# A change to a kernel

A Trainium2 kernel in Tile for eight cores. Each change is traced through the code before it is run; then its result is given, and at the end why.

## The inputs

From the reference program:

~~~python
kernel_name = 'mk_vit_tower_d1_tok_img256_4c2545'
~~~

The reference program's inputs, by name, type and shape, before any split over the cores:

~~~text
x: bfloat16 [16, 3, 512, 512]
L0_tok_W: bfloat16 [256, 768]
L0_tok_b: bfloat16 [256]
L0_attn_w_qkv: bfloat16 [256, 768]
L0_attn_w_out: bfloat16 [256, 256]
L0_attn_b_out: bfloat16 [256]
L0_attn_kan_a: bfloat16 [256]
L0_attn_kan_b: bfloat16 [256]
L0_ffn_sW1: bfloat16 [256, 256]
L0_ffn_sb1: bfloat16 [256]
L0_ffn_sW2: bfloat16 [256, 128]
L0_ffn_sb2: bfloat16 [128]
L0_ffn_sW3: bfloat16 [128, 256]
L0_ffn_sb3: bfloat16 [256]
L0_ffn_eW1: bfloat16 [4, 256, 128]
L0_ffn_eb1: bfloat16 [4, 128]
L0_ffn_eW2: bfloat16 [4, 128, 64]
L0_ffn_eb2: bfloat16 [4, 64]
L0_ffn_eW3: bfloat16 [4, 64, 256]
L0_ffn_eb3: bfloat16 [4, 256]
L0_ffn_gW: bfloat16 [256, 4]
L0_ffn_gb: bfloat16 [4]
~~~

## The kernel

This version passes the check below. Parts that the changes do not touch are left out, as marked.

~~~python
import itertools
from collections import deque
import numpy as np
import ml_dtypes
import concourse.tile as tile
from concourse import bass, mybir
from concourse.kernels.custom_comms.mesh import tile_mesh_allgather_device
F32 = mybir.dt.float32
BF16 = mybir.dt.bfloat16
F16 = mybir.dt.float16
I16 = mybir.dt.int16
I32 = mybir.dt.int32
ACTF = mybir.ActivationFunctionType
ALU = mybir.AluOpType
AX = mybir.AxisListType
PSUM = bass.MemoryType.PSUM
NTOK = 1024
CW = 512
CSC = 65536.0 / (4.0 * np.pi)
WSC = 16.0
MR = 1.5 * 2.0**23 * 2048.0
SINSC = float(2.0 * np.pi / 65536.0 * (1.0 - 1e-6))
PSC = 32.0 ** -0.5
EPS = 1e-5
def input_shard_spec():
    return {"x": (("core_a", "core_b", "hbm"), None, None, None)}
def _consts():
# ... lines 28 to 69 left out
    tri = np.tile((np.arange(4)[None, :] < np.arange(4)[:, None]).astype(np.float32).reshape(1, 16), (128, 4))
    mask = np.concatenate([mask.reshape(128, 32), isl, tri], axis=1)
    blk = np.zeros((128, 128), np.float32)
# ... lines 73 to 80 left out
class K:
    def __init__(self, tc, ins, out, dev):
        self.tc, self.nc, self.ins, self.out, self.dev = tc, tc.nc, ins, out, dev
        self.lag = deque()
    def pa(self):
        return self.psa.tile([128, 1024], F32, name="pa")
    def pd(self):
        return self.psd.tile([128, 512], F32, name="pd")
    def mm(self, out, lhsT, rhs, start, stop):
        for ct in range(lhsT.shape[-1] // 32):
            c = slice(32 * ct, 32 * ct + 32)
            self.nc.tensor.matmul(out[c], lhsT=lhsT[:, c], rhs=rhs, start=start, stop=stop,
                                  tile_position=(0, 32 * ct), skip_group_check=True)
    def pump(self, n=1):
        for _ in range(n):
            if self.lag:
                self.lag.popleft()()
    def setup(self):
        nc, ins, C = self.nc, self.ins, self.const
        cs = _consts()
        shapes = dict(ident=BF16, mag=F16, ru=F16, rv=F16, rr=BF16, mask=F32, rep=BF16, sel=BF16, blk=BF16)
        self.t = t = {n: C.tile(list(cs[n].shape), d, name="c_" + n) for n, d in shapes.items()}
        def table(n, eng):
            eng.dma_start(out=t[n][:], in_=nc.inline_tensor(cs[n], name="tab_" + n)[:, :])
        wn, wq = [v[:].rearrange("p a b -> p (a b)")[:, 0:1536].rearrange("p (t k) -> p t k", t=2) for v in self.vt]
        tokb = C.tile([128, 2], BF16, name="tokb")
        ab = C.tile([16, 2, 8, 2], BF16, name="ab")
        self.ones256 = C.tile([128, 128], BF16, name="ones256")
# ... lines 109 to 129 left out
        for _ in range(9):
            nc.tensor.matmul(pw[:], lhsT=self.ones256[:], rhs=warm, start=True, stop=True)
        self.wt = C.tile([96, 8, 2, 128], BF16, name="wt")
        idn = self.id3[:, 0, 0:128]
        wn2 = self.kT[1][:].rearrange("p a b -> p (a b)")[:, 0:1536].rearrange("p (t x i r) -> p t x i r", t=2, x=8, i=2)
        for et, cp in ((0, nc.vector.tensor_copy), (1, nc.scalar.copy)):
            cp(wn2[:, et, :, :, :], wn[:, et, :].rearrange("p (r x i) -> p x i r", x=8, i=2))
        for q in range(2):
            ps = self.pd()
            pb = ps[0:96, :].bitcast(BF16).rearrange("p (x t f) -> p x t f", x=4, t=2)
            for x in range(4):
                for et in range(2):
                    src = wn2[:, et, 4 * q + x, :, :].rearrange("p i r -> p (i r)")
                    nc.tensor.transpose(pb[:, x, et, :], src, idn)
            nc.vector.tensor_copy(self.wt[:, 4 * q:4 * q + 2, :, :], pb[:, 0:2, :, :])
            nc.scalar.copy(self.wt[:, 4 * q + 2:4 * q + 4, :, :], pb[:, 2:4, :, :])
        for _ in range(8):
            nc.tensor.matmul(pw[:], lhsT=self.ones256[:], rhs=warm, start=True, stop=True)
        self.tokb = C.tile([128, 2], F32, name="f_tokb")
        nc.vector.tensor_copy(self.tokb[:], tokb[:])
        self.epst = C.tile([128, 1], F32, name="epst")
        nc.vector.memset(self.epst[:], EPS)
        self.lncs = C.tile([128, 1], F32, name="lncs")
        nc.vector.memset(self.lncs[:], float(np.log(CSC / WSC)))
        self.row4096 = C.tile([128, 512], F16, name="row4096")
        nc.vector.memset(self.row4096[:], 4096.0)
        o = self.ones128 = C.tile([128, 128], BF16, name="ones128")
        nc.vector.memset(o[:], 1.0)
        self.ones32, self.onesr, self.onesr16 = o[:, 0:32], o[0:1, :], o[0:16, :]
        self.wq = C.tile([128, 2, 256], F16, name="wq")
        self.wkd = C.tile([128, 2, 4, 2, 2, 32], F16, name="wkd")
        self.wk = C.tile([128, 2, 256], F16, name="wk")
        self.wv = C.tile([128, 2, 256], F16, name="wv")
        self.wks = C.tile([128, 2, 2, 4, 3, 4, 8], F16, name="wks")
        nc.vector.memset(self.wks[:], 0.0)
        self.wq_in = wq
        self.ab = ab
    def scale_k(self):
        nc, wq = self.nc, self.wq_in
        for et in range(2):
            for tt in range(2):
                src = wq[:, et, 256 + 128 * tt:256 + 128 * tt + 128].rearrange("p (j s r) -> p j s r", j=4, s=4)
                for x in range(2):
                    nc.vector.tensor_scalar_mul(self.wks[:, et, tt, :, x, :, :].rearrange("p s j r -> p j s r"), src, WSC)
    def scale_rest(self):
        nc, wq = self.nc, self.wq_in
        for et in range(2):
            for m in range(2):
                nc.vector.tensor_scalar_mul(
                    self.wkd[:, et, :, :, m, :].rearrange("p h j d -> p (h j) d"),
                    wq[:, et, 256:512].rearrange("p (h d) -> p h d", d=32), WSC)
        for et in range(2):
            for tt in range(2):
                src = wq[:, et, 256 + 128 * tt:256 + 128 * tt + 128].rearrange("p (j s r) -> p j s r", j=4, s=4)
                nc.vector.tensor_scalar_mul(
                    self.wk[:, et, 128 * tt:128 * tt + 128].rearrange("p (s j r) -> p j s r", s=4, j=4), src, -WSC)
            nc.vector.tensor_scalar_mul(self.wv[:, et, :], wq[:, et, 512:768], WSC)
            nc.vector.tensor_scalar_mul(self.wq[:, et, :], wq[:, et, 0:256], WSC)
    def setup2(self):
        nc, ins, C = self.nc, self.ins, self.const
        todo = []
        def vec(name, pat, shape):
            b = C.tile(shape, BF16, name="b_" + name)
            nc.gpsimd.dma_start(out=b[:], in_=pat)
            f = C.tile(shape, F32, name="f_" + name)
            todo.append((f, b))
            return f
        def wload(name, pat, shape):
            b = C.tile(shape, BF16, name="w_" + name)
            nc.gpsimd.dma_start(out=b[:], in_=pat)
            return b
        nc.gpsimd.dma_start(out=self.t["blk"][:], in_=nc.inline_tensor(_consts()["blk"], name="tab_blk")[:, :])
        nc.gpsimd.dma_start(out=self.t["sel"][:], in_=nc.inline_tensor(_consts()["sel"], name="tab_sel")[:, :])
        self.wo = wload("wo", ins["L0_attn_w_out"][:, :].rearrange("(t p) k -> p t k", p=128), [128, 2, 256])
        with nc.allow_non_contiguous_dma("small bias vectors"):
            self.bout = vec("bout", ins["L0_attn_b_out"][:].rearrange("(t p) -> p t", p=128), [128, 2])
            self.sb1 = vec("sb1", ins["L0_ffn_sb1"][:].rearrange("(t p) -> p t", p=128), [128, 2])
            self.sb2 = vec("sb2", ins["L0_ffn_sb2"][:].rearrange("(t p) -> p t", p=128), [128, 1])
            self.eb1 = vec("eb1", ins["L0_ffn_eb1"][:, :].rearrange("e p -> p e"), [128, 4])
            self.eb2 = vec("eb2", ins["L0_ffn_eb2"][:, :].rearrange("(r e) f -> (e f) r", e=2), [128, 2])
        self.sw1 = wload("sw1", ins["L0_ffn_sW1"][:, :].rearrange("(t p) k -> p t k", p=128), [128, 2, 256])
        self.sw2 = wload("sw2", ins["L0_ffn_sW2"][:, :].rearrange("(t p) k -> p t k", p=128), [128, 2, 128])
        self.sw3 = wload("sw3", ins["L0_ffn_sW3"][:, :], [128, 256])
        self.ew1 = C.tile([128, 4, 2, 128], BF16, name="ew1")
        self.ew2 = C.tile([128, 4, 64], BF16, name="ew2")
        self.ew3 = C.tile([128, 2, 256], BF16, name="ew3")
        for e in range(4):
            nc.gpsimd.dma_start(out=self.ew1[:, e, :, :], in_=ins["L0_ffn_eW1"][e, :, :].rearrange("(t p) k -> p t k", p=128))
            nc.gpsimd.dma_start(out=self.ew2[:, e, :], in_=ins["L0_ffn_eW2"][e, :, :])
            nc.gpsimd.dma_start(out=self.ew3[64 * (e % 2):64 * (e % 2) + 64, e // 2, :], in_=ins["L0_ffn_eW3"][e, :, :])
        self.gw = wload("gw", ins["L0_ffn_gW"][:, :].rearrange("(t p) k -> p t k", p=128), [128, 2, 4])
        self.gb = wload("gb", ins["L0_ffn_gb"][:].rearrange("(o k) -> o k", o=1), [1, 4])
        self.b3 = C.tile([5, 256], BF16, name="b3")
        nc.gpsimd.dma_start(out=self.b3[0:4, :], in_=ins["L0_ffn_eb3"][:, :])
        nc.gpsimd.dma_start(out=self.b3[4:5, :], in_=ins["L0_ffn_sb3"][:].rearrange("(o k) -> o k", o=1))
        for f, b in todo:
            nc.gpsimd.tensor_copy(f[:], b[:])
    def kan_weights(self):
        nc, ab, C, W = self.nc, self.ab, self.const, self.const
        if True:
            aa = W.tile([16, 2, 16], F32, name="aa")
            abf = ab[:].rearrange("p n q r -> p (n q r)")
            nc.vector.scalar_tensor_tensor(aa[:].rearrange("p n w -> p (n w)"), abf, -1.0, abf, ALU.mult, ALU.max)
            mn = W.tile([16, 16], F32, name="mn")
            nc.vector.tensor_tensor(mn[:], aa[:, 0, :], aa[:, 1, :], ALU.min)
            nc.vector.tensor_tensor(aa[:, 0, :], aa[:, 0, :], aa[:, 1, :], ALU.max)
            nc.vector.scalar_tensor_tensor(mn[:], mn[:], 0.41422, aa[:, 0, :], ALU.mult, ALU.add)
            nc.vector.tensor_reduce(aa[:, 1, 0:1], mn[:], AX.X, ALU.add)
            kb = W.tile([16, 1], BF16, name="kb")
            nc.vector.tensor_scalar_mul(kb[:], aa[:, 1, 0:1], 1.03 * PSC)
            fr = W.tile([16, 2, 2, 8], F32, name="fr")
            nc.vector.tensor_tensor(fr[:, 0, :, :], ab[:, :, :, 1], ab[:, :, :, 0], ALU.add)
            nc.vector.tensor_tensor(fr[:, 1, :, :], ab[:, :, :, 1], ab[:, :, :, 0], ALU.subtract)
            fq = W.tile([16, 2, 2, 2, 4], F32, name="fq")
            for b in range(4):
                hi, lo = fr[:, :, :, 4 + b], fr[:, :, :, 3 - b]
                nc.vector.tensor_tensor(fq[:, :, 0, :, b], hi, lo, ALU.add)
                nc.vector.tensor_tensor(fq[:, :, 1, :, b], hi, lo, ALU.subtract)
            gc = W.tile([16, 2, 2, 2, 4], BF16, name="gc")
            for tA in range(2):
                for tC in range(2):
                    for tB in range(2):
                        n = tA + tB + tC
                        x = 1 if n % 2 == 0 else 0
                        nc.vector.tensor_scalar_mul(gc[:, tA, tC, tB, :], fq[:, tC, tB, x, :], 1.0 if n < 2 else -1.0)
            yield
            ps = self.pd()
            nc.tensor.matmul(ps[:, 0:1], lhsT=self.onesr16[:], rhs=kb[:], start=True, stop=True)
            self.kb = C.tile([128, 1], F32, name="kbound")
            nc.vector.tensor_copy(self.kb[:], ps[:, 0:1])
            ps = self.pd()
            for tA in range(2):
                nc.tensor.matmul(ps[:, 0:16], lhsT=self.t["rep"][:, 128 * tA:128 * tA + 128],
                                 rhs=gc[:, tA, :, :, :].rearrange("p c b q -> p (c b q)"),
                                 start=(tA == 0), stop=(tA == 1))
            self.wT = C.tile([128, 2, 32], BF16, name="wT")
            mk = self.t["mask"][:, 0:32].rearrange("p (g v) -> p g v", g=4)
            for m in range(2):
                src = ps[:, 8 * m:8 * m + 8].rearrange("p (o v) -> p o v", o=1).to_broadcast([128, 4, 8])
                nc.vector.tensor_tensor(self.wT[:, m, :].rearrange("p (g v) -> p g v", g=4), mk, src, ALU.mult)
    def load_x(self, b, c, engs):
        xt = self.big.tile([128, 16, 512], BF16, name="big")
        x = self.ins["x"]
        n = 0
        for ch in range(3):
            src = x[b, ch, 256 * c:256 * c + 256, :].rearrange("(n y) w -> y n w", y=16)
            for r, w in ((16 * ch, 0), (48 + 16 * ch, 1)):
                engs[n % len(engs)].dma_start(out=xt[r:r + 16, :, 0:512 - w], in_=src[:, :, w:])
                n += 1
        self.xt[b, c] = xt
    def embed(self, b, c, hb=None):
        nc = self.nc
        xt = self.xt[b, c]
        sl = slice(CW * c, CW * c + CW)
        for et in range(2):
            ps = self.pd()
            for i in range(8):
                self.mm(ps[:].rearrange("p (n w) -> p n w", n=16), self.wt[:, i, et, :],
                        xt[0:96, :, :].rearrange("p n (w x) -> p n w x", x=16)[:, :, :, 2 * i], i == 0, i == 7)
                yield
            if hb is not None:
                nc.scalar.activation(hb[:, et, :], ps[:], ACTF.Identity, bias=self.tokb[:, et:et + 1])
            nc.vector.tensor_scalar_add(self.h[b][:, et, sl], ps[:], self.tokb[:, et:et + 1])
        yield
    def ln(self, h, hb, n, bias, fast, have=False):
        nc, wk = self.nc, self.work
        if not have:
            if fast:
                nc.scalar.copy(hb, h)
                yield
            else:
                nc.gpsimd.tensor_copy(hb, h)
                yield
                yield
            yield
        pm = self.pd()
        for et in range(2):
            self.mm(pm[:, 0:n], self.ones256[:], hb[:, et, :], et == 0, et == 1)
        hc = wk.tile([128, 2, CW], F32, name="hc")
        sq = wk.tile([128, 2, CW], BF16, name="sq")
        for et in range(2):
            nc.vector.tensor_tensor(hc[:, et, 0:n], h[:, et, :], pm[:, 0:n], ALU.subtract)
            if fast:
                nc.scalar.activation(sq[:, et, 0:n], hc[:, et, 0:n], ACTF.Square)
            else:
                nc.vector.tensor_tensor(sq[:, et, 0:n], hc[:, et, 0:n], hc[:, et, 0:n], ALU.mult)
        for _ in range(4):
            yield
        pv = self.pd()
        for et in range(2):
            self.mm(pv[:, 0:n], self.ones256[:], sq[:, et, 0:n], et == 0, et == 1)
        yield
        lv = wk.tile([128, CW], F32, name="lv")
        nc.scalar.activation(lv[:, 0:n], pv[:, 0:n], ACTF.Ln, bias=self.epst[:])
        rs = lv
        if bias is None:
            nc.scalar.activation(rs[:, 0:n], lv[:, 0:n], ACTF.Exp, scale=-0.5)
        else:
            nc.scalar.activation(rs[:, 0:n], lv[:, 0:n], ACTF.Exp, scale=-0.5, bias=bias[:])
        yield
        self.lnout = hc, rs
    def ln1(self, b, c, fast, hb=None):
        nc, wk = self.nc, self.work
        sl = slice(CW * c, CW * c + CW)
        have = hb is not None
        if not have:
            hb = wk.tile([128, 2, CW], BF16, name="hb", bufs=2)
        yield from self.ln(self.h[b][:, :, sl], hb[:], CW, self.lncs, fast, have)
        hc, rs = self.lnout
        xn = wk.tile([128, 2, CW], F16, name="xn", bufs=2)
        for et in range(2):
            nc.vector.tensor_tensor(xn[:, et, :], hc[:, et, :], rs[:], ALU.mult)
        self.xn[b, c] = xn
        yield
    def kproj_direct(self, b, c):
        nc, wk = self.nc, self.work
        sl = slice(CW * c, CW * c + CW)
        xn = self.xn[b, c]
        ck = self.t["mag"][:, 256:352]
        for t in range(2):
            for s in range(4):
                ps = self.pd()
                for et in range(2):
                    self.mm(ps[0:96, :], self.wks[:, et, t, s, :, :, :].rearrange("p x j r -> p (x j r)"), xn[:, et, :], et == 0, False)
                    yield
                self.mm(ps[0:96, :], ck, self.row4096[:], False, True)
                y = ps[0:96, :].bitcast(I16).rearrange("p (n s) -> p n s", s=2)[:, :, 0]
                hi = wk.tile([128, CW], F16, name="hi", bufs=2)
                nc.vector.tensor_scalar(hi[0:96, :], y, MR, MR, ALU.add, ALU.subtract)
                nc.vector.scalar_tensor_tensor(self.ys[t][0:96, s, sl], y, self.isl[0:96, 0:1], hi[0:96, :], ALU.mult, ALU.subtract)
                yield
    def kproj(self, b, c, fast):
        nc, wk = self.nc, self.work
        sl = slice(CW * c, CW * c + CW)
        xn = self.xn[b, c]
        engs = [nc.sync, nc.gpsimd] if fast else [nc.sync]
        n = 0
        for t in range(2):
            ps = self.pd()
            for et in range(2):
                self.mm(ps[:], self.wk[:, et, 128 * t:128 * t + 128], xn[:, et, :], et == 0, False)
                yield
            self.mm(ps[:], self.t["mag"][:, 0:128], self.row4096[:], False, True)
            y = ps[:].bitcast(I16).rearrange("p (n s) -> p n s", s=2)[:, :, 0]
            hi = wk.tile([128, CW], F16, name="hi", bufs=2)
            lo = wk.tile([128, CW], F16, name="lo", bufs=2)
            nc.vector.tensor_scalar(hi[:], y, MR, MR, ALU.add, ALU.subtract)
            nc.vector.tensor_tensor(lo[:], hi[:], y, ALU.subtract)
            ys = self.ys[t]
            for s in range(4):
                for x, q in ((0, hi), (1, lo)):
                    engs[n % len(engs)].dma_start(out=ys[32 * x:32 * x + 32, s, sl], in_=q[32 * s:32 * s + 32, :])
                    n += 1
            yield
    def qv(self, b, c, fast):
        nc = self.nc
        sl = slice(CW * c, CW * c + CW)
        xn = self.xn[b, c]
        for t in range(2):
            ps = self.pd()
            for et in range(2):
                self.mm(ps[:], self.wq[:, et, 128 * t:128 * t + 128], xn[:, et, :], et == 0, et == 1)
                yield
            qc = self.work.tile([128, CW], BF16, name="qc", bufs=4)
            nc.vector.tensor_scalar_mul(qc[:], ps[:], 1.0 / CSC)
            qa = self.work.tile([128, CW], BF16, name="qa")
            nc.vector.tensor_scalar(qa[:].bitcast(I16), qc[:].bitcast(I16), 0x7FFF, None, ALU.bitwise_and)
            for j in range(4):
                for m in range(2):
                    r = 64 * (j % 2) + 32 * m
                    nc.sync.dma_start(out=self.qz[b][r:r + 32, 4 * t + j, sl], in_=qc[32 * j:32 * j + 32, :])
            yield
            ps = self.pd()
            self.mm(ps[:], self.t["blk"][:], qa[:], True, True)
            nc.vector.tensor_reduce(self.fl[b][:, 2 * c + t:2 * c + t + 1], ps[:], AX.X, ALU.max)
            yield
        for p2 in range(2):
            ps = self.pd()
            for i in range(2):
                kt = 2 * p2 + i
                for et in range(2):
                    self.mm(ps[:, 256 * i:256 * i + 256], xn[:, et, 128 * kt:128 * kt + 128], self.wv[:, et, :], i == 0 and et == 0, et == 1)
                yield
            nc.vector.tensor_scalar_mul(self.vt[b][:, 4 * c + 2 * p2:4 * c + 2 * p2 + 2, :], ps[:].rearrange("p (i f) -> p i f", i=2), 1.0 / CSC)
            yield
    def mc(self, b, c):
        nc = self.nc
        sl = slice(CW * c, CW * c + CW)
        xn = self.xn[b, c]
        for hp2 in range(2):
            pc = self.pa()
            for i in range(2):
                hp = 2 * hp2 + i
                o = pc[:, CW * i:CW * i + CW]
                for et in range(2):
                    self.mm(o, self.wkd[:, et, hp, :, :, :].rearrange("p j m d -> p (j m d)"), xn[:, et, :], et == 0, False)
                self.mm(o, self.t["mag"][:, 128:256], self.row4096[:], False, True)
            y = pc[:].bitcast(I16).rearrange("p (h n s) -> p h n s", h=2, s=2)[:, :, :, 0]
            nc.scalar.activation(self.kT[b][:, 2 * hp2:2 * hp2 + 2, sl], y, ACTF.Sin, scale=SINSC)
            self.pump()
            yield
    def sin_tile(self, pp, name, bufs):
        o = self.uvp.tile([128, 2, CW], BF16, name=name, bufs=bufs)
        y = pp[:].bitcast(I16).rearrange("p (h n s) -> p h n s", h=2, s=2)[:, :, :, 0]
        self.nc.scalar.activation(o[:], y, ACTF.Sin, scale=SINSC)
        return o
    def kan(self, b):
        nc = self.nc
        ru = self.t["ru"][:].rearrange("p (j k f) -> p j k f", j=4, k=2)
        rv = self.t["rv"][:].rearrange("p (j f) -> p j f", j=4)
        rr = self.t["rr"][:].rearrange("p (s f) -> p s f", s=2)
        def T(P, st, g, jj, m):
            v, u = st["v"], st["u"]
            Tt = self.pd()
            for sp in range(2):
                for k in range(2):
                    q = 64 * sp + 32 * k
                    nc.tensor.matmul(Tt[q:q + 32, :], lhsT=self.wT[:, m, :], rhs=u[sp, k][:, jj, :],
                                     start=True, stop=True, tile_position=(0, q))
            z = self.zp.tile([128, CW], BF16, name="z")
            nc.vector.tensor_tensor(z[:], Tt[:], v[:, jj, :], ALU.mult)
            st["z", jj, m] = z
        def R(blk, st, g, hp, sl):
            if g == 0:
                blk["P"] = self.pd()
            P = blk["P"]
            for jj in range(2):
                for m in range(2):
                    q = 32 * (2 * jj + m)
                    nc.tensor.matmul(P[q:q + 32, :], lhsT=rr[:, g, :], rhs=st["z", jj, m][:],
                                     start=(g == 0), stop=(g == 1), tile_position=(0, q), skip_group_check=True)
            if g == 1:
                nc.vector.tensor_tensor(self.kT[b][:, hp, sl], P[:], self.kT[b][:, hp, sl], ALU.mult)
        for c in range(2):
            sl = slice(CW * c, CW * c + CW)
            for hp in range(4):
                t, j0 = hp // 2, 2 * (hp % 2)
                ys = self.ys[t]
                blk = {}
                for g in range(2):
                    st = {"u": {}}
                    for x in range(5):
                        pp = self.pa()
                        sp, k = divmod(max(x - 1, 0), 2)
                        for jj in range(2):
                            for ct in range(4):
                                if x == 0:
                                    w, y = rv[0:96, j0 + jj, 32 * (ct % 2):32 * (ct % 2) + 32], ys[0:96, 2 * g + ct // 2, sl]
                                else:
                                    w, y = ru[0:96, j0 + jj, k, 32 * ct:32 * ct + 32], ys[0:96, 2 * g + sp, sl]
                                nc.tensor.matmul(pp[32 * ct:32 * ct + 32, CW * jj:CW * jj + CW], lhsT=w, rhs=y,
                                                 start=True, stop=True, tile_position=(0, 32 * ct))
                        if x == 0:
                            st["v"] = self.sin_tile(pp, "vb", 2)
                        else:
                            st["u"][sp, k] = self.sin_tile(pp, "ub", 8)
                        self.pump()
                        yield
                    for jj in range(2):
                        for m in range(2):
                            self.lag.append(lambda st=st, g=g, jj=jj, m=m: T(None, st, g, jj, m))
                    self.lag.append(lambda blk=blk, st=st, g=g, hp=hp, sl=sl: R(blk, st, g, hp, sl))
    def attn(self, b):
        nc = self.nc
        def AV(blk, p, kt, t):
            if kt == 0:
                blk["av"] = self.pd()
            av = blk["av"]
            v4 = lambda x: x[:].rearrange("p j (h q) -> p j h q", h=2)
            for hl in range(2):
                for jj in range(2):
                    j = 2 * hl + jj
                    h = 4 * t + j
                    nc.tensor.matmul(av[32 * j:32 * j + 32, 0:256], lhsT=self.vt[b][:, kt, 32 * h:32 * h + 32], rhs=v4(p)[:, jj, hl, :],
                                     start=(kt == 0), stop=(kt == 7), tile_position=(0, 32 * j), skip_group_check=True)
            for hl in range(2):
                for jj in range(2):
                    j = 2 * hl + jj
                    nc.tensor.matmul(av[32 * j:32 * j + 32, 256:512], lhsT=self.ones32c[b][:], rhs=v4(p)[:, jj, hl, :],
                                     start=False, stop=(kt == 7), tile_position=(0, 32 * j), skip_group_check=True)
            if kt == 7:
                rc = self.work.tile([128, 256], F32, name="rc")
                nc.vector.reciprocal(rc[:], av[:, 256:512])
                nc.vector.tensor_tensor(self.oT[b][:, t, blk["qs"]], av[:, 0:256], rc[:], ALU.mult)
                if b == 1:
                    nc.vector.tensor_tensor(self.oT[b][:, t, blk["qs"]], self.oT[b][:, t, blk["qs"]], self.oS[:, t, blk["qs"]], ALU.add)
        self.exp_table()
        for qc in range(4):
            qs = slice(256 * qc, 256 * qc + 256)
            for t in range(2):
                blk = {"qs": qs, "n": 2 * qc + t}
                for kt in range(8):
                    ks = slice(128 * kt, 128 * kt + 128)
                    S = self.pa()
                    for hl in range(2):
                        for jj in range(2):
                            for ct in range(4):
                                nc.tensor.matmul(S[32 * ct:32 * ct + 32, 512 * jj + 256 * hl:512 * jj + 256 * hl + 256],
                                                 lhsT=self.kT[b][:, 2 * t + hl, 128 * kt + 32 * ct:128 * kt + 32 * ct + 32],
                                                 rhs=self.qz[b][:, 2 * (2 * t + hl) + jj, qs],
                                                 start=(hl == 0), stop=True, tile_position=(0, 32 * ct), skip_group_check=True)
                    p = self.uvp.tile([128, 2, CW], BF16, name="ub", bufs=8)
                    nc.scalar.activation(p[:].rearrange("p j q -> p (j q)"), S[:], ACTF.Exp, scale=PSC)
                    self.lag.append(lambda blk=blk, p=p, kt=kt, t=t: AV(blk, p, kt, t))
                    self.pump(max(0, min(2, len(self.lag) - 2)))
                    yield
    def ffn(self, b, off, N, fast=False):
        yield from self.ffn_a(b, off, N, fast)
        yield from self.ffn_b(b, off, N, fast)
    def ffn_a(self, b, off, N, fast=False):
        nc, wk = self.nc, self.work
        nt = N // 128
        sl = slice(off, off + N)
        h2 = wk.tile([128, 2, CW], F32, name="h2")
        hb2 = wk.tile([128, 2, CW], BF16, name="hb", bufs=2)
        for et in range(2):
            ps = self.pd()
            for t in range(2):
                self.mm(ps[:, 0:N], self.wo[:, t, 128 * et:128 * et + 128], self.oT[b][:, t, sl], t == 0, t == 1)
                yield
            nc.vector.scalar_tensor_tensor(h2[:, et, 0:N], ps[:, 0:N], self.bout[:, et:et + 1], self.h[b][:, et, sl], ALU.add, ALU.add)
        yield
        yield from self.ln(h2[:, :, 0:N], hb2[:, :, 0:N], N, None, fast)
        hc, rs = self.lnout
        xn = wk.tile([128, 2, CW], BF16, name="xn2", bufs=2)
        for et in range(2):
# ... lines 556 to 559 left out
        pg = self.pd()
        g3 = pg[:, 0:4 * nt].rearrange("p (n e) -> p n e", n=nt)
        for n in range(nt):
            for et in range(2):
                nc.tensor.matmul(g3[:, n, :], lhsT=xn[:, et, n:N:nt], rhs=self.gw[:, et, :], start=(et == 0), stop=False)
            nc.tensor.matmul(g3[:, n, :], lhsT=self.onesr[:], rhs=self.gb[:], start=False, stop=True)
        yield
        V = nc.vector
        def small(name, shape, d=F32):
            return wk.tile(shape, d, name=name)
        def bc(a):
            return a[:].rearrange("p (n o) -> p n o", o=1).to_broadcast([128, nt, 4])
        mx = small("mx", [128, nt])
        V.tensor_reduce(mx[:], g3, AX.X, ALU.max)
        ex = small("ex", [128, nt, 4])
        V.tensor_tensor(ex[:], g3, bc(mx), ALU.subtract)
        yield
        nc.scalar.activation(ex[:], ex[:], ACTF.Exp)
        sm = small("sm", [128, nt])
        V.tensor_reduce(sm[:], ex[:], AX.X, ALU.add)
        V.reciprocal(sm[:], sm[:])
        pr = small("pr", [128, nt, 4])
        V.tensor_tensor(pr[:], ex[:], bc(sm), ALU.mult)
        cnt = small("cnt", [128, nt, 4])
        gt = small("gt", [128, 4 * nt, 4])
        eq = small("eq", [128, 4 * nt, 4])
        for n in range(nt):
            other = pr[:, n, :].rearrange("p (o e) -> p o e", o=1).to_broadcast([128, 4, 4])
            own = pr[:, n, :].rearrange("p (e o) -> p e o", o=1).to_broadcast([128, 4, 4])
            V.tensor_tensor(gt[:, 4 * n:4 * n + 4, :], other, own, ALU.is_gt)
            V.tensor_tensor(eq[:, 4 * n:4 * n + 4, :], other, own, ALU.is_equal)
        tri = self.t["mask"][:, 33:97].rearrange("p (n e) -> p n e", e=4)[:, 0:4 * nt, :]
        V.tensor_tensor(eq[:], eq[:], tri, ALU.mult)
        V.tensor_tensor(gt[:], gt[:], eq[:], ALU.add)
        V.tensor_reduce(cnt[:].rearrange("p n e -> p (n e)"), gt[:], AX.X, ALU.add)
        V.tensor_scalar(cnt[:], cnt[:], 1.5, None, ALU.is_lt)
        V.tensor_reduce(mx[:], pr[:], AX.X, ALU.max)
        V.tensor_tensor(pr[:], pr[:], bc(mx), ALU.subtract)
        yield
        yield
        nc.scalar.activation(pr[:], pr[:], ACTF.Exp)
        yield "PRE"
        V.tensor_tensor(pr[:], pr[:], cnt[:], ALU.mult)
        V.tensor_reduce(sm[:], pr[:], AX.X, ALU.add)
        V.reciprocal(sm[:], sm[:])
        wt = wk.tile([128, nt, 5], BF16, name="wtt", bufs=2)
        nc.gpsimd.memset(wt[:], 1.0)
        V.tensor_tensor(wt[:, :, 0:4], pr[:], bc(sm), ALU.mult)
        yield
        self.fs[b, off] = hb2, xn, wt
    def ffn_b(self, b, off, N, fast=False):
        nc, wk, V = self.nc, self.work, self.nc.vector
        nt = N // 128
        hb2, xn, wt = self.fs[b, off]
        def evac(o, ps, bias, act):
            if act:
                nc.scalar.activation(o, ps, ACTF.Relu, bias=bias)
            else:
                V.tensor_scalar(o, ps, bias, 0.0, ALU.add, ALU.max)
        s1 = wk.tile([128, 2, CW], BF16, name="s1")
        for q in range(2):
            ps = self.pd()
            for et in range(2):
                self.mm(ps[:, 0:N], self.sw1[:, et, 128 * q:128 * q + 128], xn[:, et, 0:N], et == 0, et == 1)
            evac(s1[:, q, 0:N], ps[:, 0:N], self.sb1[:, q:q + 1], fast == 2)
            yield
        e1s = []
        for e in range(4):
# ... lines 628 to 630 left out
            e1 = wk.tile([128, CW], BF16, name="e1", bufs=4)
            evac(e1[:, 0:N], pe1[:, 0:N], self.eb1[:, e:e + 1], fast)
            e1s.append(e1)
            yield
        pt = self.pd()
        ptb = pt[:].bitcast(BF16)
        for n in range(nt):
            nc.tensor.transpose(ptb[0:5, 128 * n:128 * n + 128], wt[:, n, :], self.id3[:, 0, 0:128])
        wT = wk.tile([5, CW], BF16, name="wTt")
        V.tensor_copy(wT[:, 0:N].rearrange("e (p n) -> e n p", n=nt), ptb[0:5, 0:N].rearrange("e (n p) -> e n p", n=nt))
        yield
        s2 = wk.tile([128, CW], BF16, name="s2")
        ps = self.pd()
# ... lines 644 to 647 left out
        g2 = wk.tile([128, 2, CW], BF16, name="g2")
        e2s = []
        for r in range(2):
# ... lines 651 to 656 left out
            e2 = wk.tile([128, CW], BF16, name="e2", bufs=2)
# ... lines 658 to 667 left out
        for n2 in range(nt // 2):
# ... lines 669 to 686 left out
            yield
    def exp_table(self):
        self.nc.scalar.preload_act_table_set("natural_log_exp_and_others")
    def drive(self, main, fillers, flush=False):
        todo = [[a, z, st, g, 0] for a, z, st, g in fillers]
        n = 0
        for _ in main:
            n += 1
            for f in list(todo):
                a, z, st, g, _n = f
                if n < a:
                    continue
                want = st * (n - a + 1) / (z - a + 1) if n < z else 1e9
                while f[4] < want:
                    f[4] += 1
                    try:
                        next(g)
                    except StopIteration:
                        todo.remove(f)
                        break
        if flush:
            self.flush()
        for f in todo:
            for _ in f[3]:
                pass
    def flag(self, b):
        nc, wk, C = self.nc, self.work, self.const
        mx = wk.tile([128, 1], F32, name="flm")
        nc.vector.tensor_reduce(mx[:], self.fl[b][:, 0:4], AX.X, ALU.max)
        nc.vector.tensor_scalar(mx[:], mx[:], self.kb[:, 0:1], None, ALU.mult)
        bad = wk.tile([128, 1], BF16, name="flb")
        nc.vector.tensor_scalar(bad[:], mx[:], 64.0, None, ALU.is_le)
        yield
        ps = self.pd()
        self.mm(ps[:, 0:1], self.ones128[:], bad[:], True, True)
        u = C.tile([128, 1], F32, name=f"unsafe{b}")
        nc.vector.tensor_scalar(u[:], ps[:, 0:1], 127.5, None, ALU.is_lt)
        cz = wk.tile([128, 1], F32, name="flz")
        nc.vector.tensor_scalar(cz[:], ps[:, 0:1], 127.5, 2.0**-64, ALU.is_ge, ALU.max)
        ic = C.tile([128, 1], F32, name=f"unscale{b}")
        nc.vector.tensor_scalar(ic[:], u[:], PSC * 2.0**64, PSC, ALU.mult, ALU.max)
        big = wk.tile([128, 1], F32, name="flg")
        nc.vector.tensor_scalar(big[:], u[:], 2.0**96, 1.0, ALU.mult, ALU.max)
        nc.vector.tensor_scalar(self.ones32c[b][:], self.ones32[:], big[:, 0:1], None, ALU.mult)
        for k in range(4):
            q = self.qz[b][:, 2 * k:2 * k + 2, :]
            nc.vector.tensor_scalar(q, q, cz[:, 0:1], None, ALU.mult)
        self.uns[b], self.unscale[b] = u, ic
        yield
    def guard(self):
        nc = self.nc
        cnt = self.const.tile([1, 1], I32, name="cnt_unsafe")
        nc.vector.tensor_tensor(cnt[:], self.uns[0][0:1, :], self.uns[1][0:1, :], ALU.add)
        rv = nc.values_load(cnt[0:1, 0:1], min_val=0, max_val=2)
        with self.tc.If(rv > 0):
            self.attn_max(0)
            for _ in self.ffn(0, 0, 512):
                pass
            self.attn_max(1)
    def attn_max(self, b):
        nc, wk = self.nc, self.work
        for h in range(8):
            for qt in range(8):
                qs = slice(128 * qt, 128 * qt + 128)
                S = self.pa()
                for k in range(2):
                    nc.tensor.matmul(S[:, 512 * k:512 * k + 512], lhsT=self.qz[b][:, h, qs], rhs=self.kT[b][:, h // 2, 512 * k:512 * k + 512], start=True, stop=True)
                mx = wk.tile([128, 1], F32, name="fmx")
                nc.vector.tensor_reduce(mx[:], S[:], AX.X, ALU.max)
                nc.vector.tensor_scalar(mx[:], mx[:], self.unscale[b][:, 0:1], -1.0, ALU.mult, ALU.mult)
                p = self.uvp.tile([128, 2, CW], BF16, name="ub", bufs=8)
                pf = p[:].rearrange("p j q -> p (j q)")
                sm = wk.tile([128, 1], F32, name="fsm")
# ... lines 760 to 764 left out
                for kt in range(8):
                    nc.tensor.transpose(tb[:, 128 * kt:128 * kt + 128], pf[:, 128 * kt:128 * kt + 128], self.id3[:, 0, 0:128])
                pT = self.uvp.tile([128, 2, CW], BF16, name="ub", bufs=8)
                pTf = pT[:].rearrange("p j q -> p (j q)")
                nc.vector.tensor_copy(pTf, tb)
                o = self.pd()
                r = slice(32 * (h % 4), 32 * (h % 4) + 32)
                for kt in range(8):
                    nc.tensor.matmul(o[r, 0:128], lhsT=self.vt[b][:, kt, 32 * h:32 * h + 32], rhs=pTf[:, 128 * kt:128 * kt + 128],
                                     start=(kt == 0), stop=(kt == 7), tile_position=(0, r.start))
                if b == 0:
                    nc.vector.tensor_copy(self.oT[b][r, h // 4, qs], o[r, 0:128])
                else:
                    nc.vector.tensor_scalar(self.oS[r, h // 4, qs], o[r, 0:128], self.uns[b][r, 0:1], None, ALU.mult)
    def until(self, gen, mark):
        for x in gen:
            yield
            if x == mark:
                return
    def flush(self):
        while self.lag:
            self.pump()
    def run(self):
        tc, nc = self.tc, self.nc
        P = lambda n, b: tc.sbuf_pool(name=n, bufs=b)
        Q = lambda n, b: tc.psum_pool(name=n, bufs=b)
        with (P("const", 1) as self.const, P("pers", 1) as pers, P("big", 2) as self.big,
              Q("psa", 2) as self.psa, Q("psd", 4) as self.psd):
            self.xt, self.xn, self.fs = {}, {}, {}
            t8 = lambda n: pers.tile([128, 4, NTOK], BF16, name=n)
            self.h = [pers.tile([128, 2, NTOK], F32, name=f"h{b}") for b in range(2)]
            self.vt = [pers.tile([128, 8, 256], BF16, name=f"vt{b}") for b in range(2)]
            self.ys = [pers.tile([128, 4, NTOK], F16, name=f"ys{t}") for t in range(2)]
            self.kT = [t8("kT0"), t8("kT1")]
            pe_act = {mybir.EngineType.PE, mybir.EngineType.Activation}
            self.uns, self.unscale = {}, {}
            self.oS = pers.tile([128, 2, NTOK], BF16, name="oS")
            self.ones32c = [pers.tile([128, 32], BF16, name=f"ones32c{b}") for b in range(2)]
            self.fl = [pers.tile([128, 16], F32, name=f"fl{b}") for b in range(2)]
            self.qz = [pers.tile([128, 8, NTOK], BF16, name="qz0"), None]
            run = lambda *gs: [None for g in gs for _ in g]
            ch = itertools.chain
            def step(g, n):
                for _ in range(n):
                    next(g)
            with P("work", 1) as self.work, P("uvp", 1) as self.uvp, P("zp", 5) as self.zp:
                with tc.manual_schedule(engines=pe_act):
                    with tc.manual_schedule(engines={mybir.EngineType.DVE}):
                        self.setup()
                        self.isl = self.t["mask"][:, 32:33]
                        nc.gpsimd.memset(self.qz[0][:], 0.0)
                        self.setup2()
                        nc.gpsimd.memset(self.oS[:], 0.0)
                        hb0 = [self.work.tile([128, 2, CW], BF16, name="hb", bufs=2) for _ in range(2)]
                        run(self.embed(0, 0, hb0[0]))
                        self.load_x(1, 0, [nc.sync])
                        a, e1 = self.ln1(0, 0, True, hb0[0]), self.embed(0, 1, hb0[1])
                        step(a, 1)
                        self.scale_k()
                        kw = self.kan_weights()
                        step(kw, 1)
                        step(e1, 8)
                        step(a, 6)
                        self.scale_rest()
                        kp = self.kproj_direct(0, 0)
                        run(e1, kw)
                        self.load_x(1, 1, [nc.sync])
                        run(a)
                        a = self.ln1(0, 1, True, hb0[1])
                        step(kp, 6)
                        step(a, 1)
                        step(kp, 6)
                        run(a)
                    self.phases(kp, run, ch)
    def phases(self, kp, run, ch):
        nc = self.nc
        self.drive(ch(self.mc(0, 0), self.kan(0)),
                   [(1, 8, 13, kp), (8, 20, 7, self.kproj(0, 1, True)), (20, 24, 3, self.mc(0, 1)),
                    (12, 40, 18, self.embed(1, 0)), (40, 62, 18, self.embed(1, 1)),
                    (24, 50, 15, self.qv(0, 0, False)), (50, 78, 15, self.qv(0, 1, False)), (79, 81, 3, self.flag(0))])
        qk = self.big.tile([128, 16, 512], BF16, name="big")
        self.qz[1] = qk[:].rearrange("p (h i) n -> p h (i n)", i=2)
        nc.gpsimd.memset(self.qz[1], 0.0)
        orr = self.big.tile([128, 16, 512], BF16, name="big")
        orr = orr[:].rearrange("p (i h) (n) -> p i (h n)", i=4)
        self.oT = [orr[:, i, :].rearrange("p (t n) -> p t n", t=2) for i in range(2)]
        self.res = [orr[:, 2 + i, :].rearrange("p (n f) -> p n f", n=8) for i in range(2)]
        f00 = self.ffn(0, 0, 512)
        self.drive(self.attn(0),
                   [(1, 10, 11, self.ln1(1, 0, False)), (11, 17, 7, self.kproj(1, 0, False)),
                    (12, 21, 11, self.ln1(1, 1, False)), (22, 28, 7, self.kproj(1, 1, False)),
                    (18, 40, 15, self.qv(1, 0, False)), (40, 60, 15, self.qv(1, 1, False)), (61, 63, 3, self.flag(1)),
                    (36, 62, 23, self.until(f00, "PRE"))])
        self.drive(ch(self.mc(1, 0), self.mc(1, 1), self.kan(1)), [(3, 60, 26, f00)], True)
        self.guard()
        self.send(0, 0, 512)
        snd = lambda b, o, n: self.act(lambda: self.send(b, o, n))
        self.drive(self.attn(1), [(1, 17, 24, self.ffn_a(0, 512, 512)), (18, 34, 26, ch(self.ffn_b(0, 512, 512), snd(0, 512, 512))),
                                  (36, 50, 24, self.ffn_a(1, 0, 512)), (51, 64, 26, ch(self.ffn_b(1, 0, 512), snd(1, 0, 512))),
                                  (52, 64, 24, self.ffn_a(1, 512, 256))], True)
        self.drive(self.ffn_a(1, 768, 256, True), [(1, 18, 21, ch(self.ffn_b(1, 512, 256, 2), snd(1, 512, 256)))])
        run(self.ffn_b(1, 768, 256, True))
        self.send(1, 768, 256)
    def act(self, f):
        f()
        yield
    def send(self, b, off, N):
        tc, nc = self.tc, self.nc
        nt = N // 128
        src = self.res[b][:, off // 128:off // 128 + nt, :].rearrange("p n e -> p (n e)")
        if self.dev:
            nc.sync.dma_start(out=self.out[b, off:off + N, :].rearrange("(p n) e -> p (n e)", n=nt), in_=src)
            return
        grp = [list(range(8))]
        dst = self.out[:, :, :].rearrange("(r b) t e -> b r t e", b=2)[b, :, off:off + N, :].rearrange("r (p n) e -> r p (n e)", n=nt)
        if b == 1:
            flat = lambda x: x[:].rearrange("p h n -> p (h n)").bitcast(BF16)
# ... lines 882 to 886 left out
        every = nc.dram_tensor(f"every{b}_{off}", [8, 128, nt * 256], BF16)
        mine = nc.dram_tensor(f"mine{b}_{off}", [128, nt * 256], BF16)
        nc.sync.dma_start(out=mine[:, :], in_=src)
        tile_mesh_allgather_device(tc, every[:, :, :], mine[:, :], replica_groups=grp)
        nc.sync.dma_start(out=dst, in_=every[:, :, :])
def body(tc, ins, out, dev=False):
    K(tc, ins, out, dev).run()
def kernel(tc, ins, outs):
    body(tc, ins, outs[0])
~~~

## The check

Each version is built for the chip and then run in the instruction-level simulator with its race detector on. The run must end, and the outputs must be finite and agree with the reference within bounds. A version can fail by a data race, a semaphore race, a deadlock, NaN or inf, wrong values, a read of memory that it has not written, or a refusal by the build. The simulator fills memory that was never written with NaN and refuses most reads of bytes that still belong to an earlier tile. Tile gives a tile its slot at its first write; tiles of one tag take their slots in the order in which the code first writes them, while other ready work may be reordered; a deadlock over slots is found when the kernel is built.

## Change 1, to the kernel above

~~~diff
--- before.py
+++ after.py
@@ -175,16 +175,16 @@
         nc, wq = self.nc, self.wq_in
         for et in range(2):
             for m in range(2):
-                nc.vector.tensor_scalar_mul(
+                nc.gpsimd.tensor_scalar_mul(
                     self.wkd[:, et, :, :, m, :].rearrange("p h j d -> p (h j) d"),
                     wq[:, et, 256:512].rearrange("p (h d) -> p h d", d=32), WSC)
         for et in range(2):
             for tt in range(2):
                 src = wq[:, et, 256 + 128 * tt:256 + 128 * tt + 128].rearrange("p (j s r) -> p j s r", j=4, s=4)
-                nc.vector.tensor_scalar_mul(
+                nc.gpsimd.tensor_scalar_mul(
                     self.wk[:, et, 128 * tt:128 * tt + 128].rearrange("p (s j r) -> p j s r", s=4, j=4), src, -WSC)
-            nc.vector.tensor_scalar_mul(self.wv[:, et, :], wq[:, et, 512:768], WSC)
-            nc.vector.tensor_scalar_mul(self.wq[:, et, :], wq[:, et, 0:256], WSC)
+            nc.gpsimd.tensor_scalar_mul(self.wv[:, et, :], wq[:, et, 512:768], WSC)
+            nc.gpsimd.tensor_scalar_mul(self.wq[:, et, :], wq[:, et, 0:256], WSC)
     def setup2(self):
         nc, ins, C = self.nc, self.ins, self.const
         todo = []
@@ -289,9 +289,12 @@
                 yield
             if hb is not None:
                 nc.scalar.activation(hb[:, et, :], ps[:], ACTF.Identity, bias=self.tokb[:, et:et + 1])
-            nc.vector.tensor_scalar_add(self.h[b][:, et, sl], ps[:], self.tokb[:, et:et + 1])
-        yield
-    def ln(self, h, hb, n, bias, fast, have=False):
+            if hb is not None and c == 1:
+                nc.scalar.activation(self.h[b][:, et, sl], ps[:], ACTF.Identity, bias=self.tokb[:, et:et + 1])
+            else:
+                nc.vector.tensor_scalar_add(self.h[b][:, et, sl], ps[:], self.tokb[:, et:et + 1])
+        yield
+    def ln(self, h, hb, n, bias, fast, have=False, switch=False):
         nc, wk = self.nc, self.work
         if not have:
             if fast:
@@ -320,6 +323,8 @@
             self.mm(pv[:, 0:n], self.ones256[:], sq[:, et, 0:n], et == 0, et == 1)
         yield
         lv = wk.tile([128, CW], F32, name="lv")
+        if switch:
+            self.exp_table()
         nc.scalar.activation(lv[:, 0:n], pv[:, 0:n], ACTF.Ln, bias=self.epst[:])
         rs = lv
         if bias is None:
@@ -328,13 +333,13 @@
             nc.scalar.activation(rs[:, 0:n], lv[:, 0:n], ACTF.Exp, scale=-0.5, bias=bias[:])
         yield
         self.lnout = hc, rs
-    def ln1(self, b, c, fast, hb=None):
+    def ln1(self, b, c, fast, hb=None, switch=False):
         nc, wk = self.nc, self.work
         sl = slice(CW * c, CW * c + CW)
         have = hb is not None
         if not have:
             hb = wk.tile([128, 2, CW], BF16, name="hb", bufs=2)
-        yield from self.ln(self.h[b][:, :, sl], hb[:], CW, self.lncs, fast, have)
+        yield from self.ln(self.h[b][:, :, sl], hb[:], CW, self.lncs, fast, have, switch)
         hc, rs = self.lnout
         xn = wk.tile([128, 2, CW], F16, name="xn", bufs=2)
         for et in range(2):
@@ -502,11 +507,15 @@
                     h = 4 * t + j
                     nc.tensor.matmul(av[32 * j:32 * j + 32, 0:256], lhsT=self.vt[b][:, kt, 32 * h:32 * h + 32], rhs=v4(p)[:, jj, hl, :],
                                      start=(kt == 0), stop=(kt == 7), tile_position=(0, 32 * j), skip_group_check=True)
-            for hl in range(2):
-                for jj in range(2):
-                    j = 2 * hl + jj
-                    nc.tensor.matmul(av[32 * j:32 * j + 32, 256:512], lhsT=self.ones32c[b][:], rhs=v4(p)[:, jj, hl, :],
-                                     start=False, stop=(kt == 7), tile_position=(0, 32 * j), skip_group_check=True)
+            sums = [(p, kt == 7)] if b == 1 else [(blk["ps", kt - 2], False)] if kt in (3, 5, 7) else []
+            if b == 0 and kt == 7:
+                sums.append((blk["ps", 7], True))
+            for pp, last in sums:
+                for hl in range(2):
+                    for jj in range(2):
+                        j = 2 * hl + jj
+                        nc.tensor.matmul(av[32 * j:32 * j + 32, 256:512], lhsT=self.ones32c[b][:], rhs=v4(pp)[:, jj, hl, :],
+                                         start=False, stop=last, tile_position=(0, 32 * j), skip_group_check=True)
             if kt == 7:
                 rc = self.work.tile([128, 256], F32, name="rc")
                 nc.vector.reciprocal(rc[:], av[:, 256:512])
@@ -530,6 +539,11 @@
                                                  start=(hl == 0), stop=True, tile_position=(0, 32 * ct), skip_group_check=True)
                     p = self.uvp.tile([128, 2, CW], BF16, name="ub", bufs=8)
                     nc.scalar.activation(p[:].rearrange("p j q -> p (j q)"), S[:], ACTF.Exp, scale=PSC)
+                    if b == 0 and kt % 2 == 1:
+                        ps = self.uvp.tile([128, 2, CW], BF16, name="vb", bufs=2)
+                        nc.gpsimd.tensor_tensor(ps[:], blk["p"][:], p[:], ALU.add)
+                        blk["ps", kt] = ps
+                    blk["p"] = p
                     self.lag.append(lambda blk=blk, p=p, kt=kt, t=t: AV(blk, p, kt, t))
                     self.pump(max(0, min(2, len(self.lag) - 2)))
                     yield
@@ -583,11 +597,10 @@
         cnt = small("cnt", [128, nt, 4])
         gt = small("gt", [128, 4 * nt, 4])
         eq = small("eq", [128, 4 * nt, 4])
-        for n in range(nt):
-            other = pr[:, n, :].rearrange("p (o e) -> p o e", o=1).to_broadcast([128, 4, 4])
-            own = pr[:, n, :].rearrange("p (e o) -> p e o", o=1).to_broadcast([128, 4, 4])
-            V.tensor_tensor(gt[:, 4 * n:4 * n + 4, :], other, own, ALU.is_gt)
-            V.tensor_tensor(eq[:, 4 * n:4 * n + 4, :], other, own, ALU.is_equal)
+        other = pr[:].rearrange("p n (o e) -> p n o e", o=1).to_broadcast([128, nt, 4, 4])
+        own = pr[:].rearrange("p n (e o) -> p n e o", o=1).to_broadcast([128, nt, 4, 4])
+        V.tensor_tensor(gt[:].rearrange("p (n a) e -> p n a e", n=nt), other, own, ALU.is_gt)
+        V.tensor_tensor(eq[:].rearrange("p (n a) e -> p n a e", n=nt), other, own, ALU.is_equal)
         tri = self.t["mask"][:, 33:97].rearrange("p (n e) -> p n e", e=4)[:, 0:4 * nt, :]
         V.tensor_tensor(eq[:], eq[:], tri, ALU.mult)
         V.tensor_tensor(gt[:], gt[:], eq[:], ALU.add)
@@ -812,6 +825,7 @@
                     with tc.manual_schedule(engines={mybir.EngineType.DVE}):
                         self.setup()
                         self.isl = self.t["mask"][:, 32:33]
+                        self.scale_rest()
                         nc.gpsimd.memset(self.qz[0][:], 0.0)
                         self.setup2()
                         nc.gpsimd.memset(self.oS[:], 0.0)
@@ -825,21 +839,16 @@
                         step(kw, 1)
                         step(e1, 8)
                         step(a, 6)
-                        self.scale_rest()
                         kp = self.kproj_direct(0, 0)
                         run(e1, kw)
                         self.load_x(1, 1, [nc.sync])
                         run(a)
-                        a = self.ln1(0, 1, True, hb0[1])
                         step(kp, 6)
-                        step(a, 1)
-                        step(kp, 6)
-                        run(a)
-                    self.phases(kp, run, ch)
-    def phases(self, kp, run, ch):
+                    self.phases(kp, self.ln1(0, 1, True, hb0[1], True), run, ch)
+    def phases(self, kp, ln01, run, ch):
         nc = self.nc
         self.drive(ch(self.mc(0, 0), self.kan(0)),
-                   [(1, 8, 13, kp), (8, 20, 7, self.kproj(0, 1, True)), (20, 24, 3, self.mc(0, 1)),
+                   [(1, 5, 6, itertools.islice(kp, 6)), (3, 12, 9, ln01), (8, 20, 13, kp), (20, 28, 7, self.kproj(0, 1, True)), (30, 35, 3, self.mc(0, 1)),
                     (12, 40, 18, self.embed(1, 0)), (40, 62, 18, self.embed(1, 1)),
                     (24, 50, 15, self.qv(0, 0, False)), (50, 78, 15, self.qv(0, 1, False)), (79, 81, 3, self.flag(0))])
         qk = self.big.tile([128, 16, 512], BF16, name="big")
~~~

### Trace

1. Hunks, in diff order.
   - `scale_rest`: six `tensor_scalar_mul` families go from `nc.vector` to `nc.gpsimd`; buffers `wkd`, `wk`, `wv`, `wq`, source view `wq_in`.
   - `embed`: for `c == 1` with `hb`, `h` is written by ScalarE from `ps`.
   - `ln`/`ln1`: new `switch` argument calls `exp_table()` before `Ln`.
   - `AV`/`attn`: for b=0 the row sums use pair sums `ps` (tag `vb`, 2 slots) made on GpSimd.
   - `ffn_a`: the compare loop becomes two `tensor_tensor` with shape [128, nt, 4, 4].
   - `run`: `scale_rest` moves up; `ln1(0, 1)` and half of `kp`'s early steps leave it.
   - `phases`: filler windows change: `islice(kp, 6)` 1–5, `ln01` 3–12, `kp` 8–20, `kproj(0,1)` 20–28, `mc(0,1)` 30–35. All of these use PSUM tags `pd` (4 slots) or `pa` (2 slots).

2. `scale_rest`. Operands are SBUF only, so GpSimd is legal there; the Trainium skill's PSUM page bars it only from PSUM. `self.wq_in = wq` and the four destination tiles are set at the end of `setup`, before the moved call. The load of `wq` is in the omitted part of `setup`. First reader of `wkd` is `mc(0, 0)`, traced later. Closed.

3. `embed` c=1. `nc.scalar.activation(self.h[b][:, et, sl], ps[:], ACTF.Identity, bias=...)` writes the same bytes and the same value `ps + tokb`. ScalarE may read PSUM. Closed.

4. `switch`. Sin calls surround the Ln/Exp pair, so tables change. The existing text already has Sin in `kan(1)` after Exp in `attn(0)` with no preload, and the ScalarE page says a back-end pass loads a table before any activation that needs one. Values are unaffected.

5. `AV` for b=0. At kt=3, 5, 7 the pairs read are ps1, ps3, ps5, and at kt=7 also ps7: eight keys, each counted once. The `kt == 0` matmul has `start=True` on columns 0:256 of each quadrant; per the PSUM page that clears the bits over the whole 2 KiB bank there, so the first sum at kt=3 overwrites columns 256:512. The last has `stop=True`. Rounding a pair to bf16 is a small error.

6. Can the `vb` slots lock in `attn(0)`? With a steady lag of two, iteration kt=5 writes ps5 on GpSimd, which needs ps1's slot, freed by AV(3). AV(3) is pumped in that same iteration, right after S(5) on TensorE, and it needs only p3 and ps1. No filler stands between. ps7 needs AV(5), pumped at kt=7; the next block's ps1 needs AV(7), pumped in its own iteration. No cycle arises.

7. `ffn_a`. `other` has n step 4, a step 0, e step 1; `own` has e step 0. Element [n, a, e] compares pr[n, e] with pr[n, a], as the loop did. Three free dims fit the three 3-D patterns of the instruction layout. Closed.

8. `phases`, data order. Steps: `mc(0,0)` yields n=1, 2; kan block k covers n=3+5k to 7+5k. ys[0] s=0,1 come from `step(kp, 6)`; s=2,3 are needed at n=8 and `islice` ends at n=5; ys[1] is needed at n=23 and `kp` ends at n=20. `xn[0,1]` is set by n=12, before `kproj(0,1)` at n=20. `mc(0,1)` ends by 35, before block c=1 at n=43. All values are produced in time.

9. `phases`, `pd` slots. Which `pd` tiles stay open across yields? TensorE is under `manual_schedule(engines=pe_act)`, so its instructions keep code order.
   - `P`: block k's lag is pumped during block k+1, T at four steps and R at the fifth. Block 2 (g=0) has R at n=22, which takes `blk["P"]`; block 3 (g=1) has T at n=23, 24, 25, 26 and R at n=27, which finishes `P`. No extra pump shifts this, since `mc(0,1)` starts at n=30.
   - `kproj(0,1)`: want = 7(n−19)/9. Calls made: 1 at n=20, 2 at 21, 3 at 22, 4 at 23 (3.11), 4 at 24 (3.89), 5 at 25, 6 at 26. Call 4 opens the t=1 `ps`; call 6 issues the `mag` matmul and evacuates it. It is open from n=23 to n=26.
   - `embed(1,0)`: want = 18(n−11)/29. At n=24 this is 8.07, so call 9 evacuates et=0 and opens the et=1 `ps`, which stays open through call 16.
   - `qv(0,0)`: want = 15(n−23)/27. Call 1 at n=24 opens its `ps`; call 2 at n=25; call 3, the evacuation, at n=27.

10. Count at n=24. The main step's T ran with `P`, `kproj`, `embed` et=0 open: four with its own, and its z multiply frees it. The fillers then leave `P`, `kproj` t=1, `embed` et=1 and `qv` open: four of four slots.

11. Main step n=25: `pump` runs T for block 3, `Tt = self.pd()`, whose first write is a matmul needing a fifth slot. Could any holder be freed earlier? `P` needs R, issued at n=27. `kproj` needs matmuls of the fillers at n=25 and 26. `embed` needs seven more accumulation rounds. `qv` needs its et=1 matmul in the n=25 filler. Every one is a TensorE instruction behind this T in TensorE order. T waits for a slot that only later TensorE work can release: a closed cycle.

12. Does the version before the change reach five? There `kproj(0,1)` spans 8–20 and `qv(0,0)` begins at 24, so `kproj` and `qv` never overlap: `P`, `embed`, one of the two, plus T gives four. The new window 20–28 creates the overlap at 24–26.

13. Weighing. Steps 2–8 close. The cycle of step 11 is fixed by generator counts and TensorE code order, not by timing. Being over slots, it should show at the build as a scheduling deadlock, before any value is computed.

Verdict before the run: it deadlocks (chance of passing: 4 in 100).

### Result

The version deadlocked.

~~~text
concourse.bass_interp.DeadlockException: Deadlock detected!
Tile big_2542 (needed by I-2543, InstMemset from kernel.py::856) is waiting for a slot of tag 'big' (without tag= or offset=, a tile's tag is its name) of pool 'big' (bufs=2); all of that tag's slots are held by big_376, big_531.
Tile pd_1166 (needed by I-1167, InstMatmult from kernel.py::452) is waiting for a slot of tag 'pd' (without tag= or offset=, a tile's tag is its name) of pool 'psd' (bufs=4); all of that tag's slots are held by pd_1078, pd_1117, pd_1145, pd_1150.
If the tiles on a line above must be live at the same time, raise bufs= for their tag or give some of them another tag.
Core 0, ins I-1168, InstMatmult from kernel.py::452 deadlocked waiting for instruction I-1167, InstMatmult from kernel.py::452 to start in instruction I-1168
Core 0, ins I-1169, InstMatmult from kernel.py::452 deadlocked waiting for instruction I-1168, InstMatmult from kernel.py::452 to start in instruction I-1169
Core 0, ins I-1172, InstTensorTensor from kernel.py::455 deadlocked waiting for instruction I-1170, InstMatmult from kernel.py::452 to complete in instruction I-1172
Core 0, ins I-1172, InstTensorTensor from kernel.py::455 deadlocked waiting for instruction I-1167, InstMatmult from kernel.py::452 to complete in instruction I-1172
Core 0, ins I-1172, InstTensorTensor from kernel.py::455 deadlocked waiting for instruction I-1169, Inst
~~~

## Why change 1 failed

Another version passed the same check. Against the failing version:

~~~diff
--- before.py
+++ after.py
@@ -848,9 +848,9 @@
     def phases(self, kp, ln01, run, ch):
         nc = self.nc
         self.drive(ch(self.mc(0, 0), self.kan(0)),
-                   [(1, 5, 6, itertools.islice(kp, 6)), (3, 12, 9, ln01), (8, 20, 13, kp), (20, 28, 7, self.kproj(0, 1, True)), (30, 35, 3, self.mc(0, 1)),
-                    (12, 40, 18, self.embed(1, 0)), (40, 62, 18, self.embed(1, 1)),
-                    (24, 50, 15, self.qv(0, 0, False)), (50, 78, 15, self.qv(0, 1, False)), (79, 81, 3, self.flag(0))])
+                   [(1, 5, 6, itertools.islice(kp, 6)), (3, 12, 9, ln01), (8, 18, 13, kp), (19, 27, 7, self.kproj(0, 1, True)), (30, 35, 3, self.mc(0, 1)),
+                    (19, 42, 18, self.embed(1, 0)), (43, 64, 18, self.embed(1, 1)),
+                    (28, 53, 15, self.qv(0, 0, False)), (54, 78, 15, self.qv(0, 1, False)), (79, 81, 3, self.flag(0))])
         qk = self.big.tile([128, 16, 512], BF16, name="big")
         self.qz[1] = qk[:].rearrange("p (h i) n -> p h (i n)", i=2)
         nc.gpsimd.memset(self.qz[1], 0.0)
~~~

The message says `pd_1166`, a `pd` tile of T, lacks a slot while `pd_1078`, `pd_1117`, `pd_1145`, `pd_1150` hold all four of `Q("psd", 4)`. The rule, from code and message: PE keeps code order (`tc.manual_schedule(engines=pe_act)`), so an accumulation left open across a `yield` keeps its slot until later PE work.

Counting calls gives the holders: `P`, opened at n=22 and closed by R at n=27; the t=1 tile of `kproj(0, 1)`, n=23 to 26; the et=1 tile of `embed(1, 0)`, opened at n=24; the first tile of `qv(0, 0)`, n=24 to 27. At n=25 `pump` issues T, a fifth. Counting ids fits: `pd_1145` plus four matmuls gives `pd_1150`; four more, then a `pa` tile, eight matmuls, a `ub` tile and its Sin, give 1166. The holders' closing matmuls sit behind I-1167. The `big` line is likely a consequence: the embeds never release their inputs.

The cure is `(28, 53, 15, self.qv(0, 0, False))`: qv opens after R at n=27 and after kproj, leaving four at most. The changed kproj and embed windows alone would still leave five at n=25 (not run). The cycle is removed, not silenced.

On a chip. The build stops while the instructions are being ordered, so no program exists and nothing reaches a chip.

The trace in hindsight. The forecast was right, by the right cause. Steps 9 to 11 decided it: the four holders at n=24 and T at n=25 recount exactly, including `kproj` 4 calls at n=23 and n=24, `embed` call 9 and `qv` call 1 at n=24. Step 12 also holds: the old windows, `kproj` 8–20 and `qv` from 24, kept the count at four.

One step is false. Step 1: "six `tensor_scalar_mul` families"; the hunk alters four calls, for `wkd`, `wk`, `wv` and `wq`.

No second fault was named. The `vb` doubt of step 6 is settled by the passing version, which keeps those lines. Step 2 noted that the load of `wq` is left out; nothing in the deadlock rested on it.

To carry over. When filler windows around an in-order PE stream are moved, count for each step the PSUM tiles of a tag held open across a `yield`, add the tile of that tag the next main step opens, and compare with that tag's `bufs`.
